# A change to a kernel

A Trainium2 kernel in raw Bass. Each change is traced through the code before it is run; then its result is given, and at the end why.

## The inputs

From the reference program:

~~~python
kernel_name = 'mk_sandwich_d2_jaxref_r8_c45b1c'
~~~

The reference program's inputs, by name, type and shape:

~~~text
L0_attn_X: float32 [2, 1024, 256]
L0_attn_Wq: float32 [256, 256]
L0_attn_bq: float32 [256]
L0_attn_Wk: float32 [256, 256]
L0_attn_bk: float32 [256]
L0_attn_Wv: float32 [256, 256]
L0_attn_bv: float32 [256]
L0_attn_Wo: float32 [256, 256]
L0_attn_bo: float32 [256]
L0_ffn_w_gate: int8 [256, 1024]
L0_ffn_w_up: int8 [256, 1024]
L0_ffn_w_down: int8 [1024, 256]
L0_ffn_s_gate: float32 [1024]
L0_ffn_s_up: float32 [1024]
L0_ffn_s_down: float32 [256]
L1_attn_W: float32 [256, 768]
L1_attn_b: float32 [768]
L1_ffn_w1: float32 [1024, 256]
L1_ffn_b1: float32 [1024]
L1_ffn_w2: float32 [256, 1024]
L1_ffn_b2: float32 [256]
~~~

## The kernel

This version passes the check below. Parts that the changes do not touch are left out, as marked.

~~~python
from contextlib import ExitStack
import numpy as np
from concourse import mybir
F32 = mybir.dt.float32
F16 = mybir.dt.float16
BF16 = mybir.dt.bfloat16
I8 = mybir.dt.int8
ALU = mybir.AluOpType
ACT = mybir.ActivationFunctionType
AX_X = mybir.AxisListType.X
P = 128
HEADS = 16
QUAD = 4
BANK = 512
EPS = 1e-5
QUANT_EPS = 1e-8
XS = 16.0
WS = 64.0
QS = 16.0
FS = 1.0 / 16.0
BIG = 3.0e38
TWICE_QQ = float(np.array([QS * QS] * 2, np.float16).view(np.float32)[0])
class Tally:
    def __init__(self, sem, step=1):
        self.sem, self.step, self.count, self.value = sem, step, 0, {}
    def mark(self, *key):
        self.count += self.step
        self.value[key] = self.count
def sandwich(nc, x_in, wq, wk, wv, wo, bqk, bv, bo, wg, wu, wd, sg, su, sd, w2, b2qkv, w1t, b1, w2t, b2, out):
    B, S, D = x_in.shape
    TOK = B * S
    NT = TOK // P
    CH = BANK
    TC = CH // P
    NC = TOK // CH
    CB = S // CH
    KC = D // P
    DH = D // HEADS
    INTER = 4 * wg.shape[1]
    FB = INTER // P
    NQ = HEADS // QUAD
    NQUADS = B * NQ
    KT = S // P
    NST = 3
    assert D == KC * P and DH * 8 == P and QUAD * 32 == P and CB == 2 and NC == 4
    whole = ExitStack()
    with whole:
        def sem(name):
            return whole.enter_context(nc.semaphore(name))
        def sb(stack, name, shape, dt):
            return stack.enter_context(nc.sbuf_tensor(name, shape, dt))
        def pb(stack, name, shape, dt):
            return stack.enter_context(nc.psum_tensor(name, shape, dt))
# ... lines 54 to 58 left out
        owed = sb(whole, "owed", [P, NT], F32)
        owes = sb(whole, "owes", [P, TC], F32)
# ... lines 61 to 78 left out
        stats_o = sb(whole, "stats_o", [P, TC, 6], F32)
        stats_x = sb(whole, "stats_x", [P, TC, 6], F32)
        mv_o = sb(whole, "mv_o", [P, TC, 2], F32)
        rstd_o = sb(whole, "rstd_o", [P, TC], F32)
        mv_x = sb(whole, "mv_x", [P, TC, 2], F32)
        rstd_x = sb(whole, "rstd_x", [P, TC], F32)
        scratch = nc.dram_tensor("qk_scratch", [HEADS, 4 * DH, TOK], F16, kind="Internal")
        den_scr = nc.dram_tensor("den_scratch", [NQUADS, QUAD, S], F32, kind="Internal")
        rec_scr = nc.dram_tensor("rec_scratch", [NQUADS, QUAD, S], F32, kind="Internal")
# ... lines 88 to 96 left out
        dve_step = sem("dve_step")
# ... lines 98 to 102 left out
        owed_done = sem("owed_done")
# ... lines 104 to 108 left out
        def then(engine, name, instruction):
            steps[name] += 1
            instruction.then_inc(step_sem[name], 1)
            engine.wait_ge(step_sem[name], steps[name])
        def ln_rows(dve, mv, stats, tiles):
            for i, t in enumerate(tiles):
                last = nc.vector.bn_stats(stats[:, i, :], t)
            then(dve, "dve", last)
            for i in range(len(tiles)):
                last = nc.vector.bn_aggr(mv[:, i, :], stats[:, i, :])
            return last
        life = ExitStack()
        VW = DH + 1
        assert (NQUADS - 1) % NST == 1
        LOADS = (((0, slice(0, 2 * DH)), (2 * DH, slice(0, DH))),
                 ((0, slice(2 * DH, 3 * DH)), (DH, slice(2 * DH, 4 * DH))))
        QK_ROWS, ROWS = 3 * DH, 3 * DH + 2
        HALF = P // 2
# ... lines 127 to 140 left out
        ps = pb(whole, "ps", [P, 8, BANK], F32)
        ph = ExitStack()
# ... lines 143 to 186 left out
        ph = ExitStack()
# ... lines 188 to 194 left out
        KINDS = [([(t, 0, 4)], (slice(t, t + 1), slice(0, 4))) for t in range(TC, KT)]
# ... lines 196 to 198 left out
        DIAGONAL = len(KINDS) - 2
        PAIRS = [(pair, kind) for pair in range(2) for kind in range(len(KINDS))]
        MAXES = 2 * len(PAIRS)
        assert sum(n for k in KINDS for _, _, n in k[0]) == KT * (KT + 1) // 2
        UNITS = [(c, j) for c in range(CB) for j in range(TC * (c + 1))]
        NU = len(UNITS)
        DIAGS = [u for u, (c, j) in enumerate(UNITS) if j >= TC * c]
        JOBS = [("q", 2, 3), ("v", 2, 1), ("q", 3, 0), ("q", 3, 1), ("v", 3, 0), ("q", 3, 2), ("q", 3, 3), ("v", 3, 1)]
        PIECES_AT = {job: (4 * n + 4, 4 * n + 6) for n, job in enumerate(JOBS)}
        PLAN = ((0, 2, 2), (0, 2, 0), (0, 2, 0), (0, 2, 0), (0, 2, 2), (0, 2, 2),
                (0, 2, 2), (0, 2, 2), (0, 2, 2), (0, 2, 0), (0, 2, 0), (0, 2, 0))
        assert sum(map(sum, PLAN)) == MAXES
        def pieces_by(n, slot):
            i, u = divmod(n, NU)
            return (i + 1) * MAXES + LEAD + sum(map(sum, PLAN[:u])) + sum(PLAN[u][:slot])
        LEAD = 8
        LAG = 2
        MAX_AT = 9
# ... lines 217 to 236 left out
        def width(u):
            c, j = UNITS[u]
            first = max(CH * c, P * j)
            return first, CH * (c + 1) - first
        def max_slot(i, n):
            return (i * (MAXES + 1) + n) % 3
        ph.close()
        life.close()
        ph = whole
        NH, NA = 6, 4
# ... lines 247 to 251 left out
        h32 = sb(ph, "h32", [P, NH, CH], F32)
        qt = sb(ph, "qt", [P, KC, TOK], F32)
        kt32 = sb(ph, "kt32", [P, 2, CH], F32)
        vt32 = sb(ph, "vt32", [P, 2, CH], F32)
        sums = sb(ph, "sums", [P, 3, KC, NC], F32)
        tot = sb(ph, "tot", [P, B, 3, KC], F32)
        sq_junk = sb(ph, "sq_junk", [P, CH], BF16)
        kv_junk = sb(ph, "kv_junk", [P, CH], BF16)
        ps_slot = [ps[:, 4 + 2 * i:6 + 2 * i, :].rearrange("p a n -> p (a n)") for i in range(2)]
        ps_blk = [ps[:, 2 * i:2 * i + 2, :] for i in range(2)]
        ORDER = []
        for word in (
                "WO:0.0 WO:0.1 WO:0.2 WO:0.3 STAT0:0 ADD0:0 LNS1:0 LNN1:0 TURN1:0 LOW1:0 WO:1.0 GU:0.0 WO:1.1 GU:0.1 "
# ... lines 265 to 271 left out
                "DOWN1:3.3 TURN2:1 QKV:0.2 QKV:1.0 QKV:1.1 QKV:1.2 LNN2:2 TURN2:2 LNS2:3 KV:1 LOW2:2 LNN2:3 QKV:2.0 "
                "BACK:0 FACTOR:0 STAT2:0 TURN2:3 LOW2:3 QKV:2.1 QKV:2.2 ADD2:0 QKV:3.0 KV:2 LNS3:0 BACK:1 STAT2:1 LNN3:0 "
                "QKV:3.1 KV:3 LOW3:0 ADD2:1 QKV:3.2 FACTOR:1 LNS3:1 TURN3:0 STAT2:2 UP:0.0 UP:0.1 LNN3:1 BACK:2 ADD2:2 "
                "UP:0.2 TURN3:1 LOW3:1 UP:0.3 BACK:3 LNS3:2 STAT2:3 UP:1.0 LNN3:2 UP:1.1 ADD2:3 UP:1.2 LNS3:3 LOW3:2 "
                "UP:1.3 TURN3:2 DOWN3:0.0 DOWN3:0.1 DOWN3:0.2 UP:2.0 DOWN3:0.3 LNN3:3 STAT3:0 ADD3:0 UP:2.1 TURN3:3 "
                "UP:2.2 UP:2.3 DOWN3:1.0 DOWN3:1.1 LOW3:3 DOWN3:1.2 UP:3.0 DOWN3:1.3 UP:3.1 DOWN3:2.0 STAT3:1 UP:3.2 "
                "UP:3.3 ADD3:1 DOWN3:2.1 DOWN3:2.2 DOWN3:2.3 DOWN3:3.0 STAT3:2 DOWN3:3.1 ADD3:2 DOWN3:3.2 "
                "DOWN3:3.3 STAT3:3.0 STAT3:3.1 ADD3:3.0 ADD3:3.1 ").split():
            kind, at = word.split(":")
            ORDER.append((kind, *(int(n) for n in at.split("."))))
        LAST = NU * (NQUADS - 1)
        EARLY_TILE = {LAST + u: i for i, u in enumerate((0, 1, 2, 3))}
        EARLY_TURN = LAST + 10
        FIRST, LATE = ORDER[:TC + 6], ORDER[TC + 6:]
        assert FIRST[0][0] == "WO" and FIRST[-2][0] == "TURN1"
        SLOTTED = ("WO", "TURN1", "DOWN1", "TURN2", "BACK", "TURN3", "DOWN3")
        TILED = ("WO", "DOWN1", "DOWN3")
        slot_use = {s[0:2]: n for n, s in enumerate(s for s in ORDER if s[0] in SLOTTED and s[2:] in ((), (0,)))}
        filled = {s[0:2]: n + 1 for n, s in enumerate(
            s for s in ORDER if s[0] in SLOTTED and s[2:] == ((TC - 1,) if s[0] in TILED else ()))}
        NPAIR = {"GU": FB, "QKV": 3, "UP": FB // 2}
        BLOCKED = [s for s in ORDER if s[0] in NPAIR]
        pair_use = {s: n for n, s in enumerate(BLOCKED)}
        def numbered(*kinds):
            return {s: n for n, s in enumerate(s for s in ORDER if s[0].rstrip("0123") in kinds)}
        outs, lns, turns = numbered("STAT"), numbered("LNN"), numbered("TURN")
        adds = {("STAT" + s[0][-1], *s[1:]): n + 1 for s, n in numbered("ADD").items()}
        def part_of(s):
            return slice(0, TC) if len(s) == 2 else slice(TC // 2 * s[2], TC // 2 * (s[2] + 1))
        HIDDEN = [(s[0], s[1], f) for s in BLOCKED if s[0] != "QKV"
                  for f in ((s[2],) if s[0] == "GU" else (2 * s[2], 2 * s[2] + 1))]
        hidden = {key: m for m, key in enumerate(HIDDEN)}
        hiddens = {s: n for n, s in enumerate(dict.fromkeys(key[0:2] for key in HIDDEN))}
        BEFORE = {"LNS1": "STAT0", "LNS2": "STAT1", "LNS3": "STAT2", "GU": "TURN1", "QKV": "TURN2", "UP": "TURN3",
                  "STAT0": "WO", "STAT1": "DOWN1", "STAT2": "BACK", "STAT3": "DOWN3", "DOWN1": "GU", "DOWN3": "UP"}
        slot_free = sem("slot_free")
        x_final = sem("x_final")
        used = {n: s for s, n in slot_use.items()}
        freed, last_reads = {}, 0
        for s in ORDER:
            if s[0] in ("ADD0", "ADD2"):
                freed[(BEFORE["STAT" + s[0][-1]], *s[1:])] = x_final, adds[("STAT" + s[0][-1], *s[1:])]
            elif s[0] in ("STAT1", "ADD3") or s[0].startswith("LOW"):
                last_reads += 1
                source = "TURN" + s[0][-1] if s[0].startswith("LOW") else BEFORE["STAT" + s[0][-1]]
                freed[(source, *s[1:])] = slot_free, last_reads
        down_made = {hiddens[(BEFORE[kind], c)]: made for (kind, c), made in filled.items() if kind.startswith("DOWN")}
        def with_lag(kind, lag):
            mine = [m for m, key in enumerate(HIDDEN) if key[0] == kind]
# ... lines 321 to 331 left out
        GATED = with_lag("GU", 1)
        HIGH = with_lag("GU", 1)
        LOW = with_lag("GU", 4) | with_lag("UP", 2)
        xn_turned = [filled[t] for t in turns]
        def high_half(engine, m):
            n = hiddens[HIDDEN[m][0:2]]
            engine.wait_ge(h32_done, m + 1)
            if n >= 2 and HIDDEN[m][2] == 0:
                engine.wait_ge(slot_made, down_made[n - 2])
            nc.scalar.activation(h_hi[:, n % 2, HIDDEN[m][2], :], h32[:, m % NH, :], ACT.Copy).then_inc(hi_done, 1)
        slot_made = sem("slot_made")
        pair_made = sem("pair_made")
        out_stats = sem("out_stats")
        out_rstd = sem("out_rstd")
# ... lines 346 to 352 left out
        lo_done = sem("lo_done")
        k_done = sem("k_done")
        q_done = sem("q_done")
        kv_done = sem("kv_done")
        factor_done = sem("factor_done")
        q_scaled = sem("q_scaled")
        half_made = sem("half_made")
        stored = sem("stored")
        pair_freed = {}
        for key, n in pair_use.items():
            kind, c, f = key
            if kind == "GU":
                pair_freed[n] = (h32_done, hidden[key] + 1)
# ... lines 366 to 369 left out
            else:
                pair_freed[n] = (kv_done, 2 * (c + 1))
        def slot_index(n):
            return 0 if n < 2 else n % 2
        def slot_of(s):
            return ps_slot[slot_index(slot_use[s[0:2]])]
        def pair_of(key):
            return ps_blk[pair_use[key] % 2]
        with nc.Block() as block:
            @block.sync
            def _(sp):
                def stacks(i, *which):
                    b, g = i // NQ, i % NQ
# ... lines 383 to 397 left out
                def max_rows(i):
                    sp.wait_ge(max_split, i + 1)
                    for r in range(2):
                        sp.dma_start(q_st[i % NST][QK_ROWS + r:P:HALF].rearrange("f p (t n) -> f (p t) n", n=P),
                                     max_hl[:, i % 2, r, :]).then_inc(max_rows_in[i % 2], 16)
                def store_den(i):
                    sp.wait_ge(o_copied, CB * (i + 1))
                    sp.dma_start(den_scr[i], o_sb[DH:P:32, i % 2, :]).then_inc(den_out, 16)
                def load_den(i):
                    sp.wait_ge(den_out, 16 * (i + 1))
                    sp.dma_start(den[:, i % 2, :], den_scr[i].rearrange("h (a b) -> (h a) b", b=32)).then_inc(den_in, 16)
                def spread_den(i):
                    sp.wait_ge(rec_done, i + 1)
                    sp.dma_start(rec_scr[i].rearrange("h (a b) -> (h a) b", b=32), den[:, i % 2, :]).then_inc(rec_out, 16)
                    sp.wait_ge(rec_out, 16 * (i + 1))
                    if i >= 2:
                        sp.wait_ge(attn_done, i - 1)
                    for h in range(QUAD):
                        sp.dma_start(rec_b[32 * h:32 * h + 32, i % 2, :],
                                     rec_scr[i, h, :].partition_broadcast(32)).then_inc(rec_in[i % 2], 16)
                def gather(i):
                    sp.wait_ge(attn_done, i + 1)
                    b, g = divmod(i, NQ)
                    for h in range(QUAD):
                        k, row = divmod((QUAD * g + h) * DH, P)
                        sp.dma_start(attn[row:row + DH, k, b * S:(b + 1) * S], o_sb[32 * h:32 * h + DH, i % 2, :])\
                            .then_inc(attn_in[i % 2], 16)
                def load_x(c):
                    src = x_in.rearrange("b (n p) d -> p (b n) d", p=P)[:, TC * c:TC * (c + 1), :]
                    sp.dma_start(x[:, TC * c:TC * (c + 1), :], src).then_inc(x_loaded[c], 16)
                def store_qk(c, blocks):
                    for u in blocks:
                        m = u // 2
                        heads = scratch[m * P // DH:(m + 1) * P // DH, :, c * CH:(c + 1) * CH]
                        for a, made in ((2 * (u % 2), qk_hi), (2 * (u % 2) + 1, qk_lo)):
                            sp.wait_ge(made, 4 * c + u + 1)
                            sp.dma_start(heads[:, a * DH:(a + 1) * DH, :], qk16[:, c % 2, a, m, :]).then_inc(qk_stored[c][m], 16)
# ... lines 435 to 488 left out
            def _(pe):
                def take_slot(s):
                    n = slot_use[s[0:2]]
                    if n == 0:
                        pe.wait_ge(max_out, NQUADS)
                        pe.wait_ge(max_read, NQUADS * MAXES)
                    elif n == 3:
                        pe.wait_ge(o_copied, CB * NQUADS)
                    else:
                        pe.wait_ge(*freed[used[n - 1 if n <= 2 else n - 2]])
                    return slot_of(s)
                def take_pair(key):
                    if pair_use[key] >= 2:
                        pe.wait_ge(*pair_freed[pair_use[key] - 2])
                    elif pair_use[key] == 0:
                        pe.wait_ge(exp_done, 2 * NU * NQUADS)
                    return pair_of(key)
                def blocks(s, halves):
                    par = turns[(BEFORE[s[0]], s[1])] % 2
                    ps = take_pair(s)
                    for i, (terms, col) in enumerate(halves):
                        cols = slice(col * P, (col + 1) * P)
                        jobs = [(w, r, k) for k in range(KC) for w, r in terms]
                        for j, (w, r, k) in enumerate(jobs):
                            last = nc.tensor.matmul(ps[:, i, :], w[:, k, cols], r[:, par, k, :],
                                                    start=j == 0, stop=j == len(jobs) - 1)
                    last.then_inc(pair_made, 1)
# ... lines 516 to 531 left out
                def stage(s):
# ... lines 533 to 543 left out
                    elif kind in ("GU", "UP", "QKV"):
                        f = s[2]
                        if f == 0:
                            pe.wait_ge(*freed[(BEFORE[kind], c)])
                        if kind == "GU":
                            blocks(s, [([(w, xt_hi), (w, xt_lo)], f) for w in (wg16, wu16)])
# ... lines 550 to 553 left out
                    elif kind in ("DOWN1", "DOWN3"):
                        n, w = hiddens[(BEFORE[kind], c)], wd16 if kind == "DOWN1" else w2_16
                        if s[2] == 0:
                            take_slot(s)
                            pe.wait_ge(lo_done, FB * (n + 1))
                            pe.wait_ge(hi_done, FB * (n + 1))
                        i = s[2]
                        to = slot_of(s)[:, i * D:(i + 1) * D]
                        if kind == "DOWN3":
                            nc.tensor.matmul(to, add3[:], bias3[:, 1, :], start=True, stop=False)
                        for f in range(FB):
                            for h in (h_hi, h_lo):
                                last = nc.tensor.matmul(to, h[:, n % 2, f, i * P:(i + 1) * P], w[:, f, :],
                                                        start=kind == "DOWN1" and f == 0 and h is h_hi,
                                                        stop=f == FB - 1 and h is h_lo)
                        if s == ("DOWN3", NC - 1, TC // 2 - 1):
                            last.then_inc(half_made, 1)
                        if i == TC - 1:
                            last.then_inc(slot_made, 1)
                    elif kind == "BACK":
                        ps = take_slot(s)
                        pe.wait_ge(q_scaled, c // CB + 1)
                        for i in range(TC):
# ... lines 577 to 580 left out
                def masks(out, half):
                    rows = slice(half * HALF, (half + 1) * HALF)
                    at = half * HALF
                    lower, upper = out[:], out.rearrange("p (b n) -> p b n", n=P)[:, :, HALF:]
                    return ((lower, pick[rows, HALF:HALF + P], behind[rows, :, at:at + P]),
                            (upper, pick[rows, 0:P], behind[rows, :, at:at + HALF]))
# ... lines 587 to 619 left out
                def turn_max(i):
                    pe.wait_ge(max_full, i + 1)
                    nc.tensor.transpose(ps_m[0:QUAD * KT, max_slot(i, MAXES), 0:P],
                                        rowmax[:, i % 2].rearrange("p h t -> p (h t)"), ident[:]).then_inc(max_turned, 1)
# ... lines 624 to 661 left out
                def pieces(stop):
                    start, stop = issued[0], min(stop, NQUADS * MAXES)
                    issued[0] = max(start, stop)
                    for m in range(start, stop, 2):
                        i, k = divmod(m, MAXES)
                        piece_pair(i, k)
                        if k == 0 and i:
                            turn_max(i - 1)
                    if start < NQUADS * MAXES <= stop:
                        turn_max(NQUADS - 1)
                def turn(c):
                    pe.wait_ge(xn_done, c + 1)
                    pe.wait_ge(consts, 3)
                    if c >= 1:
                        pe.wait_ge(xt_lo_done, c)
                    for i in range(TC):
                        for k in range(KC):
                            last = nc.tensor.transpose(ps_t[:, k, i * P:(i + 1) * P], xn[:, c % 2, i, k * P:(k + 1) * P],
                                                       ident[:])
                    last.then_inc(turned, 1)
# ... lines 682 to 747 left out
            def _(act):
                sc = 1.0 / (XS * WS)
                def stage(s):
                    kind, c = s[0:2]
                    if kind.startswith("TURN"):
# ... lines 753 to 756 left out
                        nc.scalar.activation(xt_hi[:, turns[s] % 2].rearrange("p k n -> p (k n)"), slot_of(s),
                                             ACT.Copy).then_inc(turn_hi, 1)
                    elif kind == "GU":
                        f, m = s[2], hidden[s]
# ... lines 761 to 766 left out
                        nc.scalar.activation(act_out[:, m % NA, :], pair_of(s)[:, 0, :], ACT.Silu,
                                             scale=sg_sb[:, f:f + 1]).then_inc(silu_done, 1)
                    elif kind == "UP":
                        act.wait_ge(pair_made, pair_use[s] + 1)
                        for f in (2 * s[2], 2 * s[2] + 1):
# ... lines 772 to 774 left out
                            nc.scalar.activation(h32[:, m % NH, :], src, ACT.Gelu,
                                                 bias=b1_sb[:, f:f + 1], scale=1.0 / XS).then_inc(h32_done, 1)
                            if f == 0:
                                act.wait_ge(slot_made, down_made[n - 2])
                            nc.scalar.activation(h_hi[:, n % 2, f, :], src, ACT.Gelu,
                                                 bias=b1_sb[:, f:f + 1], scale=1.0 / XS).then_inc(hi_done, 1)
                    elif kind == "QKV" and s[2] < 2:
                        f = s[2]
                        act.wait_ge(pair_made, pair_use[s] + 1)
                        for i in range(2):
# ... lines 785 to 788 left out
                            else:
                                if c >= 1:
                                    act.wait_ge(kv_done, 2 * (c - 1) + i + 1)
                                nc.scalar.activation(kt32[:, i, :], src, ACT.Identity, bias=bias, scale=sc).then_inc(k_done, 1)
                            if 4 * c + 2 * f + i:
                                act.wait_ge(q_done, 4 * c + 2 * f + i)
                            nc.scalar.activation(sq_junk[:], src, ACT.Square, bias=bias, scale=sc,
                                                 accum_out=sums[:, f, i, c:c + 1]).then_inc(q_done, 1)
                    if kind in ("GU", "DOWN1"):
                        for m in HIGH.get(s, ()):
                            high_half(act, m)
                def scale_max(i):
                    act.wait_ge(max_turned, i + 1)
                    if i:
                        act.wait_ge(max_split, i)
                    nc.scalar.activation(max_scaled[:], ps_m[0:QUAD * KT, max_slot(i, MAXES), 0:P], ACT.Copy,
                                         scale=-1.0 / (QS * QS)).then_inc(max_out, 1)
                def copy_out(n):
                    i, c = divmod(n, CB)
                    act.wait_ge(pv_done, i * NU + (TC if c == 0 else NU))
                    if i >= 2 and c == 0:
                        act.wait_ge(attn_in[i % 2], 16 * QUAD * (i // 2))
                    nc.scalar.activation(o_sb[:, i % 2, c * CH:(c + 1) * CH], ps_o, ACT.Copy).then_inc(o_copied, 1)
                for n, w in enumerate((wq, wk, wv)):
                    act.dma_start(w0f[:, :, n * D:(n + 1) * D], w.rearrange("(k p) n -> p k n", p=P)).then_inc(qkv_w_loaded, 16)
                act.dma_start(bqk_sb[:], bqk).then_inc(bqk_loaded, 16)
                act.dma_start(bv_b[:], bv.partition_broadcast(P)).then_inc(bqk_loaded, 16)
                act.wait_ge(qkv_w_loaded, 48)
                nc.scalar.activation(w0_hi[:], w0f, ACT.Copy, scale=WS).then_inc(w0_hi_done, 1)
                def high(c):
                    act.wait_ge(turned, c + 1)
                    if c >= 2:
                        act.wait_ge(v_made, 2 * (c - 1))
                        act.wait_ge(qk_made, 4 * (c - 1))
                    nc.scalar.activation(xt_hi0[:, c % 2], ps_t, ACT.Copy).then_inc(xt_hi_done, 1)
                def weight_sum(i):
                    act.wait_ge(tern_loaded, 32)
                    then(act, "act", nc.scalar.activation(below[:], w12f[:, i, :], ACT.Abs, accum_out=wsum[:, i:i + 1]))
                def widen(n, dst):
                    act.wait_ge(i8_loaded, 48)
                    nc.scalar.activation(dst[:].rearrange("p a b -> p (a b)"), i8[:, n, :], ACT.Copy).then_inc(i8_cast, 1)
                high(0)
                act.wait_ge(bq_done, 1)
                for c in range(NC):
                    for u in range(4):
# ... lines 834 to 837 left out
                        nc.scalar.activation(t32[:, n % 2, :], ps_q[u % 2], ACT.Identity,
                                             bias=bqk16[:, 2 * a + m:2 * a + m + 1], scale=QS / (XS * WS)).then_inc(qk_t32, 1)
                        act.wait_ge(qk_t32, n + 1)
                        if c >= 2:
# ... lines 842 to 857 left out
                act.wait_ge(wsum_all, 1)
                nc.scalar.activation(thr[:, 0, :], ps_w, ACT.Copy, scale=1.0 / (D * INTER)).then_inc(wsum_done, 1)
                for c in range(2, NC):
                    for m in range(KC):
# ... lines 862 to 864 left out
                for i in range(NQUADS):
                    for u in range(NU):
# ... lines 867 to 872 left out
                        for pair in range(2):
                            act.wait_ge(scores_made, 2 * n + pair + 1)
                            nc.scalar.activation(probs[:, n % 3, 2 * pair:2 * pair + 2, 0:w], ps_s[:, pair, :, 0:w],
                                                 ACT.Exp, scale=0.25 / (QS * QS)).then_inc(exp_done, 1)
                        if n == EARLY_TURN:
                            stage(FIRST[-2])
# ... lines 879 to 885 left out
            def _(pool):
                def rstd(var, dst, scale, done):
                    then(pool, "pool", nc.gpsimd.tensor_scalar(dst, var, EPS, None, ALU.add))
                    last = nc.gpsimd.tensor_tensor(dst, dst, minus_half[:, 0:dst.shape[1]], ALU.pow)
                    if scale != 1.0:
                        then(pool, "pool", last)
                        last = nc.gpsimd.tensor_scalar(dst, dst, scale, None, ALU.mult)
                    last.then_inc(done, 1)
                def stage(s):
                    kind, c = s[0:2]
                    if kind == "NORM":
                        normalise(NQUADS - 1)
                    elif kind.startswith("STAT"):
                        pool.wait_ge(out_stats, outs[s] + 1)
                        rstd(mv_o[:, part_of(s), 1], rstd_o[:, part_of(s)], 1.0, out_rstd)
                        if kind != "STAT3":
                            pool.wait_ge(out_rstd, outs[s] + 1)
                            tiles = slice(TC * c, TC * (c + 1))
                            then(pool, "pool", nc.gpsimd.tensor_tensor(owes[:], mv_o[:, :, 0], rstd_o[:], ALU.mult))
                            nc.gpsimd.tensor_tensor(owed[:, tiles], owed[:, tiles], owes[:], ALU.add).then_inc(owed_done, 1)
                            pool.wait_ge(owed_done, outs[s] + 1)
                    elif kind.startswith("LNS"):
                        pool.wait_ge(x_stats, lns[("LNN" + kind[-1], c)] + 1)
                        rstd(mv_x[:, :, 1], rstd_x[:], XS, x_rstd)
                    elif kind == "FACTOR":
                        b = c
                        pool.wait_ge(q_done, 4 * CB * (b + 1))
# ... lines 913 to 917 left out
                        then(pool, "pool", nc.gpsimd.tensor_tensor(t[:, 2], t[:, 2], t[:, 1], ALU.mult))
                        nc.gpsimd.tensor_tensor(t[:, 2], t[:, 2], t[:, 0], ALU.mult).then_inc(factor_done, 1)
                    for m in LOW.get(s, ()):
                        n, f = hiddens[HIDDEN[m][0:2]], HIDDEN[m][2]
# ... lines 922 to 924 left out
                        nc.gpsimd.tensor_tensor(h_lo[:, n % 2, f, :], h32[:, m % NH, :], h_hi[:, n % 2, f, :],
                                                ALU.subtract).then_inc(lo_done, 1)
                def normalise(i):
                    pool.wait_ge(rec_in[i % 2], 16 * QUAD * (i // 2 + 1))
                    pool.wait_ge(o_copied, CB * (i + 1))
                    nc.gpsimd.tensor_tensor(o_sb[:, i % 2, :], o_sb[:, i % 2, :], rec_b[:, i % 2, :], ALU.mult).then_inc(attn_done, 1)
                then(pool, "pool", nc.gpsimd.memset(ident[:], 0.0))
                nc.gpsimd.affine_select(out=ident[:], in_=ident[:], compare_op=ALU.not_equal, fill=1.0,
# ... lines 933 to 943 left out
                def rstd_of(c):
                    pool.wait_ge(stats_done, c + 1)
                    if c >= 2:
                        pool.wait_ge(xn_done, c - 1)
                    r = rstd0[:, c % 2, :]
                    then(pool, "pool", nc.gpsimd.tensor_scalar(r, mv0[:, c % 2, :, 1], EPS, None, ALU.add))
                    then(pool, "pool", nc.gpsimd.tensor_tensor(r, r, minus_half[:, 0:TC], ALU.pow))
                    nc.gpsimd.tensor_scalar(r, r, XS, None, ALU.mult).then_inc(rstd_done, 1)
# ... lines 952 to 965 left out
                def bias_parts(n, b):
                    rest = below[:, 0:4 * D].bitcast(F32).rearrange("p (n d) -> p n d", n=2)
                    then(pool, "pool", nc.gpsimd.tensor_copy(bias3[:, n, :], b[:]))
                    then(pool, "pool", nc.gpsimd.tensor_tensor(rest[:, n, :], b[:], bias3[:, n, :], ALU.subtract))
                    then(pool, "pool", nc.gpsimd.tensor_copy(bias3[32:64, n, :], rest[32:64, n, :]))
                    then(pool, "pool", nc.gpsimd.tensor_copy(bias3[64:96, n, :], rest[64:96, n, :]))
                    then(pool, "pool", nc.gpsimd.tensor_tensor(rest[64:96, n, :], rest[64:96, n, :], bias3[64:96, n, :],
                                                               ALU.subtract))
                    nc.gpsimd.tensor_copy(bias3[64:96, n, :], rest[64:96, n, :]).then_inc(bias_made, 1)
                    pool.wait_ge(bias_made, n + 1)
# ... lines 976 to 997 left out
                then(pool, "pool", nc.gpsimd.tensor_scalar(thr[:, 1, :], thr[:, 0, :], -0.5, None, ALU.mult))
                nc.gpsimd.tensor_scalar(thr[:, 0, :], thr[:, 0, :], 0.5, None, ALU.mult).then_inc(thr_made, 1)
                def split_max(i):
                    pool.wait_ge(max_out, i + 1)
                    if i >= 2:
                        pool.wait_ge(max_rows_in[i % 2], 32 * (i // 2))
                    hi, lo = max_hl[:, i % 2, 0, :], max_hl[:, i % 2, 1, :]
                    then(pool, "pool", nc.gpsimd.tensor_copy(hi, max_scaled[:]))
                    nc.gpsimd.tensor_tensor(lo, max_scaled[:], hi, ALU.subtract).then_inc(max_split, 1)
                    pool.wait_ge(max_split, i + 1)
                split_max(0)
                for i in range(NQUADS):
                    for k, u in enumerate(DIAGS):
                        n = i * NU + u
                        if i == 0 and k == TC:
                            pool.wait_ge(wl_hi_done, 1)
                            then(pool, "pool", nc.gpsimd.tensor_scalar(wlf[:], wlf[:], WS, None, ALU.mult))
                            nc.gpsimd.tensor_tensor(wl_lo[:], wlf[:], wl_hi[:], ALU.subtract).then_inc(wl_lo_done, 1)
                        if u == MAX_AT and i + 1 < NQUADS:
                            split_max(i + 1)
# ... lines 1018 to 1029 left out
            def _(dve):
                def stage(s):
                    kind, c = s[0:2]
                    tiles = range(TC * c, TC * (c + 1))
                    if kind == "RECIP":
                        reciprocals(NQUADS - 1)
                    elif kind.startswith("STAT"):
                        source = (BEFORE[kind], c)
                        src = slot_of(source).rearrange("p (i d) -> p i d", d=D)
                        part = part_of(s)
                        if s[2:] == (0,):
                            dve.wait_ge(half_made, 1)
                        else:
                            dve.wait_ge(slot_made, filled[source])
                        if outs[s]:
                            dve.wait_ge(x_final, outs[s] - (s[2:] == (1,)))
                        if outs[s]:
                            dve.wait_ge(owed_done, min(outs[s], 3 * NC))
                        src = src[:, part]
                        if kind == "STAT1":
                            row = sd_b[:].unsqueeze(1).broadcast_to([P, TC, D])
                            nc.vector.tensor_tensor(y[:], src, row, ALU.mult).then_inc(slot_free, 1)
                            dve.wait_ge(*freed[source])
                            src = y
                        ln_rows(dve, mv_o[:, part], stats_o[:, part], [src[:, i, :] for i in range(part.stop - part.start)])\
                            .then_inc(out_stats, 1)
                    elif kind.startswith("ADD"):
                        stat = ("STAT" + kind[-1], *s[1:])
                        source = (BEFORE[stat[0]], *s[1:])
                        part = part_of(s)
                        src = y if kind == "ADD1" else slot_of(source[0:2]).rearrange("p (i d) -> p i d", d=D)
                        dve.wait_ge(out_rstd, outs[stat] + 1)
                        dve.wait_ge(out_stats, outs[stat] + 1)
                        if kind == "ADD3":
                            for i in range(part.start, part.stop):
                                last = nc.vector.tensor_scalar(y[:, i, :], src[:, i, :], mv_o[:, i, 0:1], rstd_o[:, i:i + 1],
                                                               ALU.subtract, ALU.mult)
                            last.then_inc(slot_free, 1)
                            dve.wait_ge(*freed[source])
                            dve.wait_ge(owed_done, 3 * NC)
                            for i in range(part.start, part.stop):
                                t = TC * c + i
                                last = nc.vector.scalar_tensor_tensor(x[:, t, :], x[:, t, :], owed[:, t:t + 1], y[:, i, :],
                                                                      ALU.subtract, ALU.add)
                            last.then_inc(x_final, 1)
                        else:
                            for i in range(TC):
                                t = TC * c + i
                                last = nc.vector.scalar_tensor_tensor(x[:, t, :], src[:, i, :], rstd_o[:, i:i + 1], x[:, t, :],
                                                                      ALU.mult, ALU.add)
                            last.then_inc(x_final, 1)
                    elif kind.startswith("LNS"):
                        dve.wait_ge(x_final, adds[(BEFORE[kind], c)])
                        ln_rows(dve, mv_x, stats_x, [x[:, t, :] for t in tiles]).then_inc(x_stats, 1)
                    elif kind.startswith("LNN"):
                        dve.wait_ge(x_rstd, lns[s] + 1)
# ... lines 1086 to 1092 left out
                    elif kind.startswith("LOW"):
# ... lines 1094 to 1096 left out
                        nc.vector.tensor_tensor(xt_lo[:, par].rearrange("p k n -> p (k n)"), slot_of(turn),
                                                xt_hi[:, par].rearrange("p k n -> p (k n)"), ALU.subtract).then_inc(slot_free, 1)
                    elif kind == "KV":
                        v_blocks = ("QKV", c, 2)
# ... lines 1101 to 1126 left out
                def maxima(i, n):
                    pair, kind = PAIRS[n // 2]
                    h, (blocks, (tiles, slots)) = 2 * (n % 2) + pair, KINDS[kind]
                    dve.wait_ge(max_made, i * MAXES + n + 1)
                    if i == 0 and n == 0:
                        dve.wait_ge(masks_made, 1)
                    dst = parts[:, i % 2, h, tiles, slots]
                    src = ps_m[:, max_slot(i, n), :].rearrange("p (a b k) -> p a b k", a=dst.shape[1], b=dst.shape[2])
                    nc.vector.tensor_reduce(dst, src, axis=AX_X, op=ALU.max).then_inc(max_read, 1)
                def finish_max(i):
                    dve.wait_ge(max_read, MAXES * (i + 1))
                    if i >= 2:
                        dve.wait_ge(max_turned, i - 1)
                    nc.vector.tensor_reduce(rowmax[:, i % 2], parts[:, i % 2], axis=AX_X, op=ALU.max).then_inc(max_full, 1)
                def reciprocals(i):
                    dve.wait_ge(den_in, 16 * (i + 1))
                    nc.vector.reciprocal(den[:, i % 2, :], den[:, i % 2, :]).then_inc(rec_done, 1)
                def ternary(n):
                    if n == 0:
                        dve.wait_ge(tern_loaded, 32)
                        dve.wait_ge(thr_made, 1)
                        dve.wait_ge(act_step, 2)
                        dve.wait_ge(bias_made, 2)
                    then(dve, "dve", nc.vector.tensor_scalar(below[:], w12f[:, n, :], thr[:, 1, n:n + 1], None, ALU.is_lt))
                    then(dve, "dve", nc.vector.scalar_tensor_tensor(
                        (w1_16, w2_16)[n][:].rearrange("p a b -> p (a b)"), w12f[:, n, :], thr[:, 0, n:n + 1], below[:],
                        ALU.is_gt, ALU.subtract))
                def ln(c):
                    dve.wait_ge(x_loaded[c], 16)
                    if c >= 2:
                        dve.wait_ge(rstd_done, c - 1)
                        dve.wait_ge(stats_done, c)
                    ln_rows(dve, mv0[:, c % 2], stats0, [x[:, TC * c + i, :] for i in range(TC)]).then_inc(stats_done, 1)
                def normalise(c):
                    dve.wait_ge(rstd_done, c + 1)
                    dve.wait_ge(stats_done, c + 1)
                    if c >= 2:
                        dve.wait_ge(turned, c - 1)
                    for i in range(TC):
                        last = nc.vector.tensor_scalar(xn[:, c % 2, i, :], x[:, TC * c + i, :], mv0[:, c % 2, i, 0:1],
                                                       rstd0[:, c % 2, i:i + 1], ALU.subtract, ALU.mult)
                    last.then_inc(xn_done, 1)
                def low(c):
                    dve.wait_ge(xt_hi_done, c + 1)
                    if c >= 2:
                        dve.wait_ge(v_made, 2 * (c - 1))
                        dve.wait_ge(qk_made, 4 * (c - 1))
                    nc.vector.tensor_tensor(xt_lo0[:, c % 2], ps_t, xt_hi0[:, c % 2], ALU.subtract).then_inc(xt_lo_done, 1)
                def copy_v(c, half):
                    dve.wait_ge(v_made, 2 * c + half + 1)
                    if c == 0:
                        dve.wait_ge(bqk_loaded, 32)
                    for i in range(2):
                        last = nc.vector.scalar_tensor_tensor(
                            v_aug[:, TC * c + 2 * half + i, 0:HEADS * VW].rearrange("p (h e) -> p h e", e=VW)[:, :, 0:DH],
                            ps_v[:, i, :].rearrange("p (h d) -> p h d", d=DH),
                            1.0 / (XS * WS), bv_b[:].rearrange("p (h d) -> p h d", d=DH), ALU.mult, ALU.add)
                    last.then_inc(v_done, 1)
# ... lines 1185 to 1224 left out
def kernel(**inputs):
# ... lines 1226 to 1230 left out
    def columns(v):
        return np.ascontiguousarray(v.reshape(-1, 128).T)
    def words(v):
        return np.ascontiguousarray(v).view(np.int32)
# ... lines 1235 to 1246 left out
    for name, v in arrays.items():
        v = np.ascontiguousarray(v)
        fed[f"in_{name}"] = v
        args.append(nc.dram_tensor(f"in_{name}", list(v.shape), mb.dt.from_np(v.dtype), kind="ExternalInput").ap())
    shape = a["L0_attn_X"].shape
    out = nc.dram_tensor("out_x", list(shape), mb.dt.float32, kind="ExternalOutput").ap()
# ... lines 1253 to 1255 left out
~~~

## The check

Each version is built for the chip and then run in the instruction-level simulator with its race detector on. The run must end, and the outputs must be finite and agree with the reference within bounds. A version can fail by a data race, a semaphore race, a deadlock, NaN or inf, wrong values, a read of memory that it has not written, or a refusal by the build. The simulator fills memory that was never written with NaN and refuses most reads of bytes that still belong to an earlier tile. The race detector takes semaphore waits and drains, with what follows from them, as order. Queue order serves between TensorE's matmuls and transposes, except in the row-tile case below; on another engine it does not order a compute instruction's write after an earlier compute instruction's read, whatever the distance. It also counts as data races, when nothing orders them, two engines on one PSUM bank and 32-partition quadrant, reads included; two matmuls from different row tiles of one tiling mode into one bank and quadrant; and two Pool instructions in which different Q7 cores both read or both write the same 16 partitions, the cores being counted from each operand's start partition. A wait on an engine's compute instruction covers its earlier compute instructions. Most reads of SBUF or PSUM bytes last written under another tensor's name are refused, padding included.

## Change 1, to the kernel above

~~~diff
--- before.py
+++ after.py
@@ -255,6 +255,10 @@
         vt32 = sb(ph, "vt32", [P, 2, CH], F32)
         sums = sb(ph, "sums", [P, 3, KC, NC], F32)
         tot = sb(ph, "tot", [P, B, 3, KC], F32)
+        y_l = sb(ph, "y_l", [P, TC, D], F32)
+        stats_l = sb(ph, "stats_l", [P, TC, 6], F32)
+        mv_l = sb(ph, "mv_l", [P, TC, 2], F32)
+        rstd_l = sb(ph, "rstd_l", [P, TC], F32)
         sq_junk = sb(ph, "sq_junk", [P, CH], BF16)
         kv_junk = sb(ph, "kv_junk", [P, CH], BF16)
         ps_slot = [ps[:, 4 + 2 * i:6 + 2 * i, :].rearrange("p a n -> p (a n)") for i in range(2)]
@@ -275,8 +279,8 @@
                 "UP:0.2 TURN3:1 LOW3:1 UP:0.3 BACK:3 LNS3:2 STAT2:3 UP:1.0 LNN3:2 UP:1.1 ADD2:3 UP:1.2 LNS3:3 LOW3:2 "
                 "UP:1.3 TURN3:2 DOWN3:0.0 DOWN3:0.1 DOWN3:0.2 UP:2.0 DOWN3:0.3 LNN3:3 STAT3:0 ADD3:0 UP:2.1 TURN3:3 "
                 "UP:2.2 UP:2.3 DOWN3:1.0 DOWN3:1.1 LOW3:3 DOWN3:1.2 UP:3.0 DOWN3:1.3 UP:3.1 DOWN3:2.0 STAT3:1 UP:3.2 "
-                "UP:3.3 ADD3:1 DOWN3:2.1 DOWN3:2.2 DOWN3:2.3 DOWN3:3.0 STAT3:2 DOWN3:3.1 ADD3:2 DOWN3:3.2 "
-                "DOWN3:3.3 STAT3:3.0 STAT3:3.1 ADD3:3.0 ADD3:3.1 ").split():
+                "UP:3.3 ADD3:1 DOWN3:2.1 DOWN3:2.2 DOWN3:2.3 DOWN3:3.0 STAT3:2 DOWN3:3.1 DOWN3:3.2 "
+                "DOWN3:3.3 STAT3:3.0 ADD3:2 STAT3:3.1 STAT3:3.2 ADD3:3.0 ADD3:3.1 ADD3:3.2 ").split():
             kind, at = word.split(":")
             ORDER.append((kind, *(int(n) for n in at.split("."))))
         LAST = NU * (NQUADS - 1)
@@ -294,10 +298,17 @@
         pair_use = {s: n for n, s in enumerate(BLOCKED)}
         def numbered(*kinds):
             return {s: n for n, s in enumerate(s for s in ORDER if s[0].rstrip("0123") in kinds)}
+        PARTS = (slice(0, 2), slice(2, 3), slice(3, 4))
         outs, lns, turns = numbered("STAT"), numbered("LNN"), numbered("TURN")
         adds = {("STAT" + s[0][-1], *s[1:]): n + 1 for s, n in numbered("ADD").items()}
         def part_of(s):
-            return slice(0, TC) if len(s) == 2 else slice(TC // 2 * s[2], TC // 2 * (s[2] + 1))
+            return slice(0, TC) if len(s) == 2 else PARTS[s[2]]
+        LATE_ADDS = [s for s in ORDER if s[0] == "ADD3" and s[1] >= NC // 2]
+        scaled = {("STAT3", *s[1:]): n + 1 for n, s in enumerate(LATE_ADDS)}
+        def moments(s):
+            return (stats_o, mv_o, rstd_o) if len(s) == 2 else (stats_l, mv_l, rstd_l)
+        def scaled_in(s):
+            return y if len(s) == 2 else y_l
         HIDDEN = [(s[0], s[1], f) for s in BLOCKED if s[0] != "QKV"
                   for f in ((s[2],) if s[0] == "GU" else (2 * s[2], 2 * s[2] + 1))]
         hidden = {key: m for m, key in enumerate(HIDDEN)}
@@ -311,7 +322,7 @@
         for s in ORDER:
             if s[0] in ("ADD0", "ADD2"):
                 freed[(BEFORE["STAT" + s[0][-1]], *s[1:])] = x_final, adds[("STAT" + s[0][-1], *s[1:])]
-            elif s[0] in ("STAT1", "ADD3") or s[0].startswith("LOW"):
+            elif s[0] == "STAT1" or s[0] == "ADD3" and s not in LATE_ADDS or s[0].startswith("LOW"):
                 last_reads += 1
                 source = "TURN" + s[0][-1] if s[0].startswith("LOW") else BEFORE["STAT" + s[0][-1]]
                 freed[(source, *s[1:])] = slot_free, last_reads
@@ -356,7 +367,8 @@
         kv_done = sem("kv_done")
         factor_done = sem("factor_done")
         q_scaled = sem("q_scaled")
-        half_made = sem("half_made")
+        part_made = sem("part_made")
+        y_made = sem("y_made")
         stored = sem("stored")
         pair_freed = {}
         for key, n in pair_use.items():
@@ -566,8 +578,8 @@
                                 last = nc.tensor.matmul(to, h[:, n % 2, f, i * P:(i + 1) * P], w[:, f, :],
                                                         start=kind == "DOWN1" and f == 0 and h is h_hi,
                                                         stop=f == FB - 1 and h is h_lo)
-                        if s == ("DOWN3", NC - 1, TC // 2 - 1):
-                            last.then_inc(half_made, 1)
+                        if s[0:2] == ("DOWN3", NC - 1) and i + 1 in [part.stop for part in PARTS[:-1]]:
+                            last.then_inc(part_made, 1)
                         if i == TC - 1:
                             last.then_inc(slot_made, 1)
                     elif kind == "BACK":
@@ -794,6 +806,15 @@
                                 act.wait_ge(q_done, 4 * c + 2 * f + i)
                             nc.scalar.activation(sq_junk[:], src, ACT.Square, bias=bias, scale=sc,
                                                  accum_out=sums[:, f, i, c:c + 1]).then_inc(q_done, 1)
+                    elif s in LATE_ADDS:
+                        stat = ("STAT3", *s[1:])
+                        rstd, src = moments(s)[2], slot_of(("DOWN3", c)).rearrange("p (i d) -> p i d", d=D)
+                        act.wait_ge(out_rstd, outs[stat] + 1)
+                        if len(s) == 2:
+                            act.wait_ge(x_final, adds[("STAT3", c - 1)])
+                        for i in range(part_of(s).start, part_of(s).stop):
+                            last = nc.scalar.activation(scaled_in(s)[:, i, :], src[:, i, :], ACT.Copy, scale=rstd[:, i:i + 1])
+                        last.then_inc(y_made, 1)
                     if kind in ("GU", "DOWN1"):
                         for m in HIGH.get(s, ()):
                             high_half(act, m)
@@ -896,14 +917,16 @@
                     if kind == "NORM":
                         normalise(NQUADS - 1)
                     elif kind.startswith("STAT"):
+                        _, mv, dst = moments(s)
+                        part = part_of(s)
                         pool.wait_ge(out_stats, outs[s] + 1)
-                        rstd(mv_o[:, part_of(s), 1], rstd_o[:, part_of(s)], 1.0, out_rstd)
-                        if kind != "STAT3":
+                        rstd(mv[:, part, 1], dst[:, part], 1.0, out_rstd)
+                        if kind != "STAT3" or s in scaled:
                             pool.wait_ge(out_rstd, outs[s] + 1)
-                            tiles = slice(TC * c, TC * (c + 1))
-                            then(pool, "pool", nc.gpsimd.tensor_tensor(owes[:], mv_o[:, :, 0], rstd_o[:], ALU.mult))
-                            nc.gpsimd.tensor_tensor(owed[:, tiles], owed[:, tiles], owes[:], ALU.add).then_inc(owed_done, 1)
-                            pool.wait_ge(owed_done, outs[s] + 1)
+                            tiles = slice(TC * c + part.start, TC * c + part.stop)
+                            then(pool, "pool", nc.gpsimd.tensor_tensor(owes[:, part], mv[:, part, 0], dst[:, part], ALU.mult))
+                            nc.gpsimd.tensor_tensor(owed[:, tiles], owed[:, tiles], owes[:, part], ALU.add).then_inc(owed_done, 1)
+                            pool.wait_ge(owed_done, 3 * NC + scaled[s] if s in scaled else outs[s] + 1)
                     elif kind.startswith("LNS"):
                         pool.wait_ge(x_stats, lns[("LNN" + kind[-1], c)] + 1)
                         rstd(mv_x[:, :, 1], rstd_x[:], XS, x_rstd)
@@ -1037,13 +1060,13 @@
                         source = (BEFORE[kind], c)
                         src = slot_of(source).rearrange("p (i d) -> p i d", d=D)
                         part = part_of(s)
-                        if s[2:] == (0,):
-                            dve.wait_ge(half_made, 1)
+                        stats, mv, _ = moments(s)
+                        if len(s) == 3 and s[2] + 1 < len(PARTS):
+                            dve.wait_ge(part_made, s[2] + 1)
                         else:
                             dve.wait_ge(slot_made, filled[source])
-                        if outs[s]:
-                            dve.wait_ge(x_final, outs[s] - (s[2:] == (1,)))
-                        if outs[s]:
+                        if outs[s] and len(s) == 2:
+                            dve.wait_ge(x_final, outs[s])
                             dve.wait_ge(owed_done, min(outs[s], 3 * NC))
                         src = src[:, part]
                         if kind == "STAT1":
@@ -1051,7 +1074,7 @@
                             nc.vector.tensor_tensor(y[:], src, row, ALU.mult).then_inc(slot_free, 1)
                             dve.wait_ge(*freed[source])
                             src = y
-                        ln_rows(dve, mv_o[:, part], stats_o[:, part], [src[:, i, :] for i in range(part.stop - part.start)])\
+                        ln_rows(dve, mv[:, part], stats[:, part], [src[:, i, :] for i in range(part.stop - part.start)])\
                             .then_inc(out_stats, 1)
                     elif kind.startswith("ADD"):
                         stat = ("STAT" + kind[-1], *s[1:])
@@ -1061,15 +1084,19 @@
                         dve.wait_ge(out_rstd, outs[stat] + 1)
                         dve.wait_ge(out_stats, outs[stat] + 1)
                         if kind == "ADD3":
-                            for i in range(part.start, part.stop):
-                                last = nc.vector.tensor_scalar(y[:, i, :], src[:, i, :], mv_o[:, i, 0:1], rstd_o[:, i:i + 1],
-                                                               ALU.subtract, ALU.mult)
-                            last.then_inc(slot_free, 1)
-                            dve.wait_ge(*freed[source])
-                            dve.wait_ge(owed_done, 3 * NC)
+                            if s in LATE_ADDS:
+                                dve.wait_ge(y_made, scaled[stat])
+                                dve.wait_ge(owed_done, 3 * NC + scaled[stat])
+                            else:
+                                for i in range(TC):
+                                    last = nc.vector.tensor_scalar(y[:, i, :], src[:, i, :], mv_o[:, i, 0:1], rstd_o[:, i:i + 1],
+                                                                   ALU.subtract, ALU.mult)
+                                last.then_inc(slot_free, 1)
+                                dve.wait_ge(*freed[source])
+                                dve.wait_ge(owed_done, 3 * NC)
                             for i in range(part.start, part.stop):
                                 t = TC * c + i
-                                last = nc.vector.scalar_tensor_tensor(x[:, t, :], x[:, t, :], owed[:, t:t + 1], y[:, i, :],
+                                last = nc.vector.scalar_tensor_tensor(x[:, t, :], x[:, t, :], owed[:, t:t + 1], scaled_in(s)[:, i, :],
                                                                       ALU.subtract, ALU.add)
                             last.then_inc(x_final, 1)
                         else:
~~~

### Trace

1. The diff, in order.
- New SBUF: `y_l` (4·D fp32), `stats_l`, `mv_l`, `rstd_l`.
- `ORDER` tail: ADD3:2 moves behind STAT3:3.0. Chunk 3 of STAT3 and ADD3 gets three parts instead of two.
- `PARTS` = tiles 0-1, tile 2, tile 3. Also new: `LATE_ADDS`, `scaled`, `moments`, `scaled_in`.
- `freed` skips late adds.
- Semaphore `half_made` becomes `part_made`; `y_made` is new.
- PE increments `part_made` after tiles i=1 and i=2 of DOWN3:3.
- ACT gains the scaling of late adds from PSUM into `y` or `y_l`.
- Pool adds mean·rstd to `owed` for late parts too.
- DVE STAT uses the new buffers, waits on `part_made`, and drops its `x_final` and `owed_done` waits for three-part entries.
- DVE ADD3 late reads the ACT result.

2. Sizes. `assert D == KC * P and DH * 8 == P` gives DH = 16, and D = 16·16 = 256. `CH = BANK` = 512 gives TC = 4, and NC = 4. A slot is `ps[:, 4 + 2 * i:6 + 2 * i, :]`, two banks, 1024 fp32, exactly TC·D. Tile i takes columns 256i to 256i+255. Tiles 0 and 1 fill the first bank; tiles 2 and 3 share the second.

3. Counters. STAT0, STAT1 and STAT2 take `outs` 0..11. STAT3:0 is 12, STAT3:1 is 13, STAT3:2 is 14, and the parts of chunk 3 are 15, 16, 17. The adds for STAT3 are 13, 14, 15, 16, 17, 18. `scaled` is 1 for chunk 2 and 2, 3, 4 for the parts. Pool raises `owed_done` to 12 through STAT2; STAT3:0 and STAT3:1 are skipped because they are not in `scaled`. Chunk 2 then brings 13, and the parts bring 14, 15, 16. `pool.wait_ge(owed_done, 3 * NC + scaled[s] ...)` asks 13..16, so the count fits.

4. Do the slots still free up? The last slotted uses are DOWN3:0, TURN3:3, DOWN3:1, DOWN3:2, DOWN3:3. The last one takes the slot of two uses earlier, DOWN3:1, freed by ADD3:1, which is not late. Its DVE code still increments `slot_free`. Nobody looks up the freeing of DOWN3:2 or DOWN3:3 in the printed lines. The dropped increments come after every other `slot_free` increment, LOW3:3 included, so no earlier target shifts.

5. Does ACT overwrite `y` while ADD3:1 reads it? ACT waits for `x_final` at `adds[("STAT3", 1)]` = 14, incremented by the last instruction of ADD3:1. That closes it. DVE reads `y` for chunk 2 after `y_made` ≥ 1, and the parts go to disjoint tiles of `y_l` with `y_made` 2, 3, 4. ACT processes its late adds in ORDER, so these values match.

6. Can `mv_o` and `rstd_o` be overwritten under chunk 2's late ADD? STAT3:3.0 now writes `stats_l` and `mv_l`, and Pool writes `rstd_l`, so chunk 2's copies survive. STAT3:2 itself waits `x_final` ≥ 14 before writing `mv_o`. Each part writes its own columns of the `_l` buffers, so the dropped waits guard nothing there.

7. Arithmetic: the old code did (src − mean)·rstd. The new one does src·rstd on ACT, and `owed` holds mean·rstd, subtracted by `x[:, t, :]` minus `owed[:, t:t + 1]`. The two agree. DVE waits `owed_done` ≥ 3·NC + scaled before that read. Pool's next write to `owed` goes to other tile columns.

8. Operands: an ACT read of PSUM with a per-partition fp32 scale in SBUF is a form the Trainium skill's ScalarE page describes ("ScalarE: Activation LUTs"), scale being an immediate or a pointer operand. Growth is 4096 + 96 + 32 + 16 = 4240 bytes per partition; the total cannot be formed from the printed lines.

9. PE against DVE on chunk 3. For DOWN3:3.1, i + 1 = 2 is in [2, 3], so `part_made` becomes 1. STAT3:3.0 then reads tiles 0-1, the first bank, while PE works at tiles 2 and 3 in the second. Different banks, so this part is clean.

10. For DOWN3:3.2, i + 1 = 3 and `part_made` becomes 2. PE goes straight on to DOWN3:3.3: `to = slot_of(s)[:, 3 * D:4 * D]`, starting with the bias matmul. `take_slot` runs only at `s[2] == 0`, so the printed code puts no wait between them. These writes land in columns 768-1023, the second bank.

11. STAT3:3.1 on DVE has s[2] + 1 = 2 < 3, so its wait is `dve.wait_ge(part_made, 2)`. Its `bn_stats` reads tile 2, columns 512-767, again the second bank, all 128 partitions. Does an earlier DVE wait cover DOWN3:3.3? STAT3:3.0 waits `part_made` 1. ADD3:2 waits `out_rstd`, `out_stats`, `y_made` 1 and `owed_done` 13, all stemming from chunk 2's statistics. None is fed by the last matmul; only `slot_made` is, and the first DVE wait on that value is in STAT3:3.2. The read and the writes are therefore unordered in one bank and in every quadrant. The skill's "PSUM — Partial Sum Buffer" page says such a pair collides even when the columns are disjoint and asks for guarding by bank and quadrant.

12. A second pair of the same kind: ACT's ADD3:3.1 reads tile 2 after `out_rstd` ≥ 17, which needs only `out_stats` 17. DVE's STAT3:3.2 reads tile 3 of the same bank after `slot_made`, with nothing between it and ACT. The same page counts ScalarE and VectorE reads as colliding. The two-half split of the earlier version followed the bank border; the three-part split does not.

13. Could ACT's ADD3:3.0 (tiles 0-1) meet DVE in one bank? By then DVE's remaining reads, tiles 2 and 3, are in the other bank. ACT's ADD3:2 reads the slot of DOWN3:2, the other pair of banks. Both are clean. No wait cycle shows: the statistics precede Pool, Pool precedes ACT, and ACT precedes the DVE add, in ORDER on each printed stage. The loops that walk `LATE`, and the output stores, are left out.

14. Weighing: counters, slots, buffer reuse and arithmetic hold. The fault met first should be the PE writes of DOWN3:3.3 against the DVE read in STAT3:3.1 in one shared bank, followed by the ACT/DVE read pair. No printed wait orders either pair. The forecast is a data race report of the PSUM bank kind.

Verdict before the run: it fails with a data race (chance of passing: 4 in 100).

### Result

The version failed with a data race.

~~~text
PsumBankConflict: PSUM bank conflict (core 0): DVE READ(ps) and the earlier PE WRITE(ps) both use PSUM bank 7, partitions 0-31, and nothing orders them: the earlier instruction is PE instruction #3001 and engine DVE is only synchronized with PE instructions through #2984.
Prior Instruction I-4136 :  PE Matmult out=[dt.float32@ps_set+3840:[[4096, 128], [1, 256]]] in=[dt.float16@w2_16_set+1792:[[2048, 128], [1, 256]], dt.float16@h_lo_set+8064:[[8192, 128], [1, 128]]] start_tensor_calc=False stop_tensor_calc=True tile_size=(128, 128) tile_position=(0, 0)  update:S[slot_made]++1
Current Instruction I-7313 : DVE BNStats wait:S[part_made]>=2 out=[dt.float32@stats_l_set+12:[[24, 128], [1, 6]]] in=[dt.float32@ps_set+3584:[[4096, 128], [1, 256]]]  update:S[dve_step]++1
~~~

## Trying a fix

Step 11 found it: the DVE `BNStats` waiting `part_made` >= 2 reads `ps_set+3584` in bank 7, beside PE #3001, which writes `ps_set+3840` and increments `slot_made`. Tiles 2 and 3 need separate banks; that also cures step 12's ACT/DVE pair and keeps three parts.

~~~diff
--- before.py
+++ after.py
@@ -386,4 +386,8 @@
         def slot_of(s):
             return ps_slot[slot_index(slot_use[s[0:2]])]
+        def tile_at(s, i):
+            if s[0:2] == ("DOWN3", NC - 1) and i == TC - 1:
+                return ps_blk[0][:, 0, 0:D]
+            return slot_of(s)[:, i * D:(i + 1) * D]
         def pair_of(key):
             return ps_blk[pair_use[key] % 2]
@@ -571,5 +575,5 @@
                             pe.wait_ge(hi_done, FB * (n + 1))
                         i = s[2]
-                        to = slot_of(s)[:, i * D:(i + 1) * D]
+                        to = tile_at(s, i)
                         if kind == "DOWN3":
                             nc.tensor.matmul(to, add3[:], bias3[:, 1, :], start=True, stop=False)
@@ -809,10 +813,11 @@
                     elif s in LATE_ADDS:
                         stat = ("STAT3", *s[1:])
-                        rstd, src = moments(s)[2], slot_of(("DOWN3", c)).rearrange("p (i d) -> p i d", d=D)
+                        rstd = moments(s)[2]
                         act.wait_ge(out_rstd, outs[stat] + 1)
                         if len(s) == 2:
                             act.wait_ge(x_final, adds[("STAT3", c - 1)])
                         for i in range(part_of(s).start, part_of(s).stop):
-                            last = nc.scalar.activation(scaled_in(s)[:, i, :], src[:, i, :], ACT.Copy, scale=rstd[:, i:i + 1])
+                            last = nc.scalar.activation(scaled_in(s)[:, i, :], tile_at(("DOWN3", c), i), ACT.Copy,
+                                                        scale=rstd[:, i:i + 1])
                         last.then_inc(y_made, 1)
                     if kind in ("GU", "DOWN1"):
@@ -1075,5 +1080,6 @@
                             dve.wait_ge(*freed[source])
                             src = y
-                        ln_rows(dve, mv[:, part], stats[:, part], [src[:, i, :] for i in range(part.stop - part.start)])\
+                        ln_rows(dve, mv[:, part], stats[:, part],
+                                [src[:, i, :] if kind == "STAT1" else tile_at(source, i) for i in range(part.start, part.stop)])\
                             .then_inc(out_stats, 1)
                     elif kind.startswith("ADD"):
~~~

Tile 3 of the last chunk moves to bank 0, tile 2 stays in bank 7, and all three engines use `tile_at`. Bank 0 should be free: before DOWN3:3.0, PE waits for `hi_done` of every UP block, whose increments follow ACT's reads of the pairs. No semaphore count or SBUF total changes. The remaining risk is a fault in the output stores or stage loops, which are left out and must cope with three parts. Chance of passing: 85 in 100.

The patched version passed the check.

The run confirms that the patched version passes; it was not run on a chip. The patch cures the fault: tile 3 of the last chunk no longer shares a bank with tile 2, no wait is added, and the three parts with their overlap stay. It gives up nothing of the change beyond using bank 0, which the pairs no longer need by then. The passing run also covers the left-out stores and stage loops.

## Why change 1 failed

The rule that decides the case is in the message and on the Trainium skill's page "PSUM — Partial Sum Buffer": two engines may not be in one bank and quadrant at once, even on disjoint columns. That page measures `PSUM_COLLISION` and wrong reads, so a run on a chip would be exposed to both when the accesses overlap. Before the change the split followed the bank border, and tiles 2-3 were read only after `slot_made`.

The trace in hindsight. The forecast was right. Steps 10 and 11 decided it, and the message confirms both. Step 12's second pair, ACT on tile 2 against DVE on tile 3, never came to a report; it follows from the same layout, and the patched version lacks it because tile 3 sits in bank 0.

To carry over. When a PSUM result is split so that one engine reads finished parts while TensorE or another reader continues, check that parts which two engines may access at the same time lie in different banks or different 32-partition quadrants, or that a wait orders the accesses. A tile border inside a bank is not enough.
